# A change to a kernel

A Trainium2 kernel in raw Bass. Each change is traced through the code before it is run; then its result is given, and at the end why.

## The inputs

From the reference program:

~~~python
kernel_name = 'mk_recurrent_d1_jaxref_r8_1667d9'
~~~

The reference program's inputs, by name, type and shape:

~~~text
L0_attn_hidden_states: float32 [2, 1024, 256]
L0_attn_in_proj_w: float32 [1344, 256]
L0_attn_conv_w: float32 [768, 4]
L0_attn_conv_b: float32 [768]
L0_attn_dt_bias: float32 [64]
L0_attn_A_log: float32 [64]
L0_attn_D: float32 [64]
L0_attn_norm_w: float32 [512]
L0_attn_out_proj_w: float32 [256, 512]
L0_ffn_router_w: float32 [256, 8]
L0_ffn_gate_w: float32 [8, 256, 512]
L0_ffn_up_w: float32 [8, 256, 512]
L0_ffn_down_w: float32 [8, 512, 256]
~~~

## The kernel

This version passes the check below. Parts that the changes do not touch are left out, as marked.

~~~python
from contextlib import ExitStack
import concourse.bass as bass
import numpy as np
from concourse import mybir
FP32 = mybir.dt.float32
I32 = mybir.dt.int32
U32 = mybir.dt.uint32
ALU = mybir.AluOpType
ACT = mybir.ActivationFunctionType
AX = mybir.AxisListType
P = 128
BATCH, SEQ, DM = 2, 1024, 256
DIN, HEADS, HD, NST, KC = 512, 64, 8, 128, 4
EXPERTS, DFF = 8, 512
EPS = 1e-5
TOK = BATCH * SEQ
TILES = TOK // P
TB = SEQ // P
GT = 4
GROUPS = TILES // GT
GW = GT * P
QB = TB // GT
DK = DM // P
HB = DIN // P
XB = HB + 2
LEVELS = 7
PAIRS = LEVELS // 2
TOP, SUF = PAIRS, PAIRS + 1
XSLOTS = SUF + 1
RW_X = DIN + HEADS
WIDE = 3
KF = DFF // P
NT = TILES + EXPERTS - 1
WE = DK * DFF * 2 + KF * DM
RW = HEADS + EXPERTS
XW = DM + 2
FXN = 4
WSLOTS = 2
FIN = 3
LAST = FIN * GT
RING_A, RING_D = 3, 5
C_ID, C_SUM, C_ONE, C_TRI = 0, 1, XSLOTS + 1, XSLOTS + 2
C_MASK = C_TRI + 1
C_REACH = C_MASK + PAIRS + 1
N_CONST = C_REACH + 5
V_BIAS, V_ALOG, V_D = 0, HEADS, 2 * HEADS
LOG1P_DEGREE = 8
FACTORS = LOG1P_DEGREE // 2
def times(lev, bit):
    return [t for t in range(P) if (t >> lev) & 1 == bit]
def sources_of(lev):
    low = times(lev, 0)
    return low if lev < WIDE else sorted(low, key=lambda t: (t % (1 << lev), t))
# ... lines 54 to 70 left out
def log1p_factors():
    cheb = np.polynomial.chebyshev.Chebyshev.interpolate(
        lambda u: np.log1p(u) / u, LOG1P_DEGREE, domain=[0, 1])
    lead = cheb.convert(kind=np.polynomial.Polynomial, domain=[0, 1], window=[0, 1]).coef[-1]
    roots = [r for r in cheb.roots() if r.imag > 0]
    assert len(roots) == FACTORS and lead > 0
    return [(s ** 0.5, -s ** 0.5 * r.real, s * r.imag ** 2)
            for r, s in zip(roots, [lead] + [1.0] * (FACTORS - 1))]
BLOCKS = HB + XB
CUT = [0, 2, 5, 8]
CHUNKS = {"rank": (1, 0), "conv": (0, 1), "flush": (0, 0), "pair": (3, 0), "head": (1, 1), "norm": (0, 0),
          "sort": (0, 0), "mid": (0, PAIRS + 3), "turn": (1, 0), "tail": (1, 0),
          "tx": (1, 0), "gu": (0, 2), "dn": (1, 0), "fy": (0, 0),
          "sum": (0, 0), "rn": (0, 0), "bring": (0, 0), "scale": (0, 0), "load": (0, 0), "fin": (0, 0), "last": (0, 0)}
ORDER = [HB + HB, HB + HB + 1, *range(HB, 2 * HB), *range(HB)]
AHEAD = 3
SORT_AT = 2
UNITS = [0, 1, 2, 2, 1, 2, 2, 1, 2, 2, 2, 2, 2, 2, 2]
TAIL_STEPS = {("tail", LAST - 1): [("rn", 0, 0), ("bring", 0, 0), ("bring", 1, 0)],
              ("head", LAST + 2): [("bring", 2, 0), ("bring", 3, 0)],
              ("tail", LAST): [("bring", 4, 0), ("bring", 5, 0)],
              ("head", LAST + 3): [("bring", 6, 0)],
              ("tail", LAST + 1): [("rn", 1, 0), *(("scale", g, 0) for g in range(FIN)),
                                   *(("load", g, 0) for g in range(FIN + 1))],
              ("tail", LAST + 2): [("rn", 2, 0)],
              ("sum", LAST + 3): [*(("fin", g, 0) for g in range(FIN)), *(("last", LAST + c, 0) for c in range(FIN))],
              ("tail", LAST + 3): [("rn", 3, 0), ("last", LAST + FIN, 0)]}
RN_TILES = [(0, LAST), (LAST, LAST + 2), (LAST + 2, LAST + 3), (LAST + 3, LAST + 4)]
def expert_unit(k):
    steps = [("tx", 0, 0)] * (k == 0)
    if k > 1:
        steps.append(("fy", k - 2, 0))
    if k < NT:
        steps.append(("gu", k, 0))
    if k + 1 < NT:
        steps.append(("tx", k + 1, 0))
    if 0 < k <= NT:
        steps.append(("dn", k - 1, 0))
    return steps
def tile_steps(t):
    u, last = t % TB, t // TB == BATCH - 1
    cut = CUT + [BLOCKS]
    ahead, early = t + 1 < TILES, u + 1 < TB
    conv = []
    if u < GT or not last:
        blocks = ORDER[cut[u % GT]:cut[u % GT + 1]]
        conv = [("conv", t // GT + 1, i) for i in blocks] + [("flush", t // GT + 1, blocks[-1])]
    done = sum(UNITS[:t])
    units = [expert_unit(k) for k in range(done, min(done + (UNITS[t] if t < len(UNITS) else 0), NT + 2))]
    steps = []
    if ahead:
        steps.append(("head", t + 1, 0))
    steps += conv[:-1] * early + [("norm", t - 1, 0)] * (u > 0) + conv[-1:] * early
    if u % GT == SORT_AT and conv:
        steps.append(("sort", t // GT + 1, 0))
    if ahead:
        steps += [("pair", t + 1, 0)] * (u % 2)
    for unit in units[:1]:
        steps += unit
    if u > 0:
        steps.append(("sum", t - 1, 0))
    steps.append(("mid", t, 0))
    if ahead:
        steps.append(("turn", t + 1, 0))
    steps += conv * (not early)
    for unit in units[1:]:
        steps += unit
    steps += [("tail", t - 1, 0)] * (u > 0)
    if not early:
        steps += [("norm", t, 0), ("sum", t, 0), ("tail", t, 0)]
    return steps
def schedule():
    first = [("conv", 0, i) for i in ORDER]
    steps = first[:5] + [("sort", 0, 0), ("rank", 0, 0)] + first[5:9] + [("pair", 0, 0)] + first[9:] + [
        ("flush", 0, ORDER[-1]), ("head", 0, 0), ("turn", 0, 0)]
    for t in range(TILES):
        for step in tile_steps(t):
            steps += [step] + TAIL_STEPS.get(step[:2], [])
    out, place, a, d = [], {}, 3 * GROUPS, 0
    for kind, t, i in steps:
        place[kind, t, i] = (a, d)
        out.append((kind, t, i, a, d))
        a, d = a + CHUNKS[kind][0], d + CHUNKS[kind][1]
    return out, place, a, d
def mixer_moe_kernel(nc, x_in, w_main, w_dr, conv_c, head_v, norm_c, w_out, w_gate, w_up, w_down,
                     consts, out):
    STEPS, AT, A_END, D_END = schedule()
    FIRST = STEPS.index(("pair", 0, 0, *AT["pair", 0, 0]))
    A_P1 = 3 * GROUPS
    FACTOR = [tuple(float(v) for v in f) for f in log1p_factors()]
    x_dram = x_in.rearrange("(t p) d -> p t d", p=P)
    xs_dram = nc.dram_tensor("x_by_expert", [NT * P, XW], FP32).ap()
    xr_dram = nc.dram_tensor("source_rows", [TILES, P, RW_X], FP32).ap()
    g_dram = nc.dram_tensor("gate_rows", [TOK + 2, DM], FP32).ap()
    o_dram = nc.dram_tensor("mixer_rows", [TOK, DM], FP32).ap()
# ... lines 166 to 169 left out
    with ExitStack() as ctx:
        def sb(name, cols, dt=FP32):
            return ctx.enter_context(nc.sbuf_tensor(name, [P, cols], dt))
        def sem(name):
            return ctx.enter_context(nc.semaphore(name))
        CONST = sb("CONST", N_CONST * P)[:, :].rearrange("p (m t) -> p m t", m=N_CONST)
        W_MAIN = sb("W_MAIN", DK * 2 * (DIN + P))[:, :].rearrange("p (k n) -> p k n", k=DK)
        W_DR = sb("W_DR", DK * RW)[:, :].rearrange("p (k n) -> p k n", k=DK)
        CONVC = sb("CONVC", XB * 5)[:, :].rearrange("p (b j) -> p b j", j=5)
        HEADV = sb("HEADV", 3 * HEADS)
        DPART = sb("DPART", 1)
        NORMC = sb("NORMC", HB)
        W_OUT = sb("W_OUT", HB * DM)[:, :].rearrange("p (b n) -> p b n", b=HB)
        DT = sb("DT", TILES * HEADS)
        DA = sb("DA", TILES * HEADS)
        PROB = sb("PROB", TILES)
        POS = sb("POS", TILES, U32)
        EXPERT_OF = sb("EXPERT_OF", NT + 1, I32)
        MHALF = sb("MHALF", TILES)
        VARS = sb("VARS", TILES)
        RNORM = sb("RNORM", TILES)
        EPSB = sb("EPSB", 1)
        EA = sb("EA", HEADS)
        ZERO = sb("ZERO", XW)[:, :]
        ARENA_COLS = 44500
        ARENA = sb("ARENA", ARENA_COLS)
        place = [0]
        def part(cols):
            at = place[0]
            place[0] += cols
            assert place[0] <= ARENA_COLS, place[0]
            return ARENA[:, at:at + cols]
        XNT_FLAT = part(DK * TOK)
        XNT = XNT_FLAT.rearrange("p (k t) -> p k t", k=DK)
        HIST = part(XB * (KC - 1)).rearrange("p (b j) -> p b j", b=XB)
        CARRY = part(XB * (KC - 1)).rearrange("p (b j) -> p b j", b=XB)
        CTERM = part(XB * (KC - 1)).rearrange("p (b j) -> p b j", b=XB)
        XBC, GATE = [], []
# ... lines 208 to 213 left out
        WEXP = part(WSLOTS * WE).rearrange("p (e c) -> p e c", e=WSLOTS)
        FX = [part(XW) for _ in range(FXN)]
        FXT = [part(DM).rearrange("p (k t) -> p k t", k=DK) for _ in range(2)]
        FT = part(DFF)
        FH = [part(DFF) for _ in range(2)]
        TZ, OC = part(DM), part(DM)
        FY = [part(DM) for _ in range(2)]
        TOKENS = part(NT).bitcast(U32)
        PB = part(NT)
        rows_at = place[0]
        XS = [part(XSLOTS * RW_X).rearrange("p (l c) -> p l c", l=XSLOTS) for _ in range(2)]
        E = part(XSLOTS * P).rearrange("p (l c h) -> p l c h", l=XSLOTS, c=2)
        ETOT = [part(P).rearrange("p (c h) -> p c h", c=2) for _ in range(2)]
        E2 = [part(XSLOTS * HEADS).rearrange("p (l h) -> p l h", l=XSLOTS) for _ in range(2)]
        GM = [part((PAIRS + 1) * P).rearrange("p (l t) -> p l t", l=PAIRS + 1) for _ in range(2)]
        GD = [part(1) for _ in range(2)]
        GJUNK = part(P)
        BC_FLAT = part(2 * PAIRS * GW)
        BC = BC_FLAT.rearrange("p (w j c n) -> p w j c n", w=2, j=PAIRS, c=GT)
        W0 = [part(P) for _ in range(2)]
        ET = [part((LEVELS + 2) * 64) for _ in range(4)]
        ETS = [part(P) for _ in range(2)]
        DAR = [part(2 * HEADS) for _ in range(2)]
        Y = [part(DIN).rearrange("p (b t) -> p b t", b=HB) for _ in range(2)]
        SQ = part(DIN).rearrange("p (b t) -> p b t", b=HB)
        SQS = GJUNK
        S = part(DIN)
        S1 = part(DIN)
        BT = [part(P) for _ in range(2)]
        O_FLAT = part(GT * DM)
        O = [O_FLAT[:, i * DM:(i + 1) * DM] for i in range(GT)]
        ZERO1 = O_FLAT[:, 0:XW]
        SPP = part(GT * HEADS)
        SPQ = part(FACTORS * GT * HEADS).rearrange("p (f c) -> p f c", f=FACTORS)
        SPB = part(FACTORS)
        place[0] = conv_end
        X = part(TILES * XW).rearrange("p (t d) -> p t d", d=XW)
        XN = X
        STATS = part(TILES * 6).rearrange("p (t s) -> p t s", t=TILES)
        MV = part(TILES * 2).rearrange("p (t s) -> p t s", t=TILES)
        VE = part(TILES)
        RS = part(TILES)
        DTR = part(TILES * RW)
        TE = TILES * EXPERTS
        SIG, R1, R2, HOT, RANK, TOTS = (part(TE) for _ in range(6))
        CUM = [part(TE), part(TE)]
        IOTA, IOTAF = part(EXPERTS), part(EXPERTS)
        IOTAT, IOTATF = part(NT * EXPERTS), part(NT * EXPERTS)
        FIRST_OF = part(TILES)
        CNTI, CNTS = part(EXPERTS).bitcast(I32), part(EXPERTS).bitcast(I32)
        CNTF, BASE128 = part(EXPERTS), part(EXPERTS)
        ENDS = [part(EXPERTS), part(EXPERTS)]
        LE = part(NT * EXPERTS)
        EXF = part(NT)
        POSF = part(TILES)
        IOTAK = part(TILES)
        assert place[0] <= rows_at, place[0]
        def rows4(flat, n):
            return flat[:, n * GT * DM:(n + 1) * GT * DM].rearrange("p (t d) -> p t d", d=DM)
        ZX, ZO = ([rows4(flat, n) for n in range(FIN)] for flat in (XNT_FLAT, CONV0_FLAT))
        LX, LG = (rows4(flat, FIN) for flat in (XNT_FLAT, CONV0_FLAT))
        ZG = [rows4(CONV0_FLAT, FIN + 1), rows4(WEXP[:, 0, :], 0), rows4(WEXP[:, 1, :], 0)]
        BANKS = [ctx.enter_context(nc.psum_tensor(f"BANK{i}", [P, 512], FP32)) for i in range(RING_A + RING_D)]
        BA, BD = BANKS[:RING_A], BANKS[RING_A:]
        def sems(names):
            return [sem(n) for n in names.split()]
        a_written, a_moved, d_written, d_moved = sems("a_written a_moved d_written d_moved")
        dve_chain, sp_chain, spq_made, spb_made = sems("dve_chain sp_chain spq_made spb_made")
        x_loaded = [sem(f"x_loaded{g}") for g in range(GROUPS)]
        ident_in, taps_in, consts_in, w_loaded, iota_made, zero_made, slots_zeroed = sems(
            "ident_in taps_in consts_in w_loaded iota_made zero_made slots_zeroed")
        var_ready, rstd_ready, xn_ready = sems("var_ready rstd_ready xn_ready")
        abs_ready, u_ready, ea_ready, da_ready, sig_ready, hot_ready = sems(
            "abs_ready u_ready ea_ready da_ready sig_ready hot_ready")
        v_ready, routed, scattered, w_out_scaled, taps_halved = sems(
            "v_ready routed scattered w_out_scaled taps_halved")
# ... lines 290 to 305 left out
        SP_OPS = FACTORS + 1
        def ident():
            return CONST[:, C_ID, :]
        def bit(ap, lev, value):
            m = 1 << lev
            return ap.rearrange("p b (q o m) -> p b q o m", o=2, m=m)[:, :, :, value, :]
        OFF, NEW = PAIRS + 1, PAIRS + 2
        def bank_of_a(n):
            return BA[n % RING_A]
        def bank_of_d(n):
            return BD[n % RING_D]
        def a_of(kind, t, j=0):
            return AT[kind, t, 0][0] + j + 1
        def d_of(kind, t, j=0):
            return AT[kind, t, 0][1] + j + 1
        def conv_of(q, i):
            return AT["conv", q, i][1] + 1
        def before(q, i):
            n = ORDER.index(i)
            return None if n == 0 or (q > 0 and n in CUT) else ORDER[n - 1]
        def nth_acc(q, i):
            return q * XB + ORDER.index(i) + 1
        def nth_tanh(q, i):
            return q * BLOCKS + ORDER.index(i) + 1
        def cols_of(t):
            return slice((t % GT) * P, (t % GT + 1) * P)
        def heads_of(ap, t, n=1):
            return ap[:, t * HEADS:(t + n) * HEADS]
        def load_gate_up(k):
            slot = k % WSLOTS
            e = nc.sync.value_load(EXPERT_OF[0:1, k:k + 1], min_val=0, max_val=EXPERTS - 1)
            for at, w in ((0, w_gate), (DK * DFF, w_up)):
                nc.sync.dma_start(WEXP[:, slot, at:at + DK * DFF].rearrange("p (k n) -> p k n", k=DK).unsqueeze(1),
                                  w[bass.ds(e, 1)].rearrange("e (k p) n -> p e k n", p=P)).then_inc(wgu_in[slot], 16)
        def load_down(k):
            slot = k % WSLOTS
            e = nc.sync.value_load(EXPERT_OF[0:1, k:k + 1], min_val=0, max_val=EXPERTS - 1)
            nc.sync.dma_start(WEXP[:, slot, 2 * DK * DFF:].rearrange("p (k n) -> p k n", k=KF).unsqueeze(1),
                              w_down[bass.ds(e, 1)].rearrange("e (k p) n -> p e k n", p=P)).then_inc(wdn_in[slot], 16)
        def load_rows(k):
            nc.sync.dma_start(FX[k % FXN].unsqueeze(1), xs_tiles[:, k:k + 1, :]).then_inc(fx_loaded[k % FXN], 16)
        @block.sync
        def _(sp):
# ... lines 349 to 365 left out
            for par, unused in enumerate((ZERO, ZERO1)):
                n = (NT + 1 - par) // 2
                sp.dma_start(xs_tiles[:, par::2, :], unused.unsqueeze(1).to_broadcast([P, n, XW])).then_inc(slots_zeroed, 16)
            def sort_rows(t):
                par = t % 2
                sp.wait_ge(a_moved, a_of("head", t))
                sp.dma_start(xr_dram[t], XS[par][:, SUF, :]).then_inc(rows_out, 16)
                sp.wait_ge(rows_out, 16 * (t + 1))
                for j in range(PAIRS):
                    if t > 1:
                        sp.wait_ge(d_moved, d_of("mid", t - 2, 1 + j))
                    for half in range(2):
                        lev = 2 * j + half
                        rows = xr_dram[t].rearrange("(q o m) c -> q o m c", o=2, m=1 << lev)[:, 0, :, :]
                        if lev >= WIDE:
                            rows = rows.rearrange("q m c -> m q c")
                        sp.dma_start(XS[par][half * 64:half * 64 + 64, j, :], rows).then_inc(rows_in[par][j], 16)
            def store_fin(g):
                sp.wait_ge(fin_made, g + 1)
                sp.dma_start(out_dram[:, g * GT:(g + 1) * GT, :], ZX[g]).then_inc(z_stored, 16)
            def store_last(t):
                sp.wait_ge(last_made, t - LAST + 1)
                sp.dma_start(out_dram[:, t:t + 1, :], LX[:, t - LAST:t - LAST + 1, :]).then_inc(z_stored, 16)
            def sp_step(kind, t, i, a, d):
                if kind == "head":
                    sort_rows(t)
                if kind == "head" and t == 0:
                    sp.wait_ge(routed, 1)
                    sp.wait_ge(scattered, 16 * TILES)
                    for k in range(WSLOTS):
                        load_rows(k)
                if kind == "head" and t == 1:
                    for k in range(WSLOTS):
                        load_gate_up(k)
                        load_down(k)
                    for k in range(WSLOTS, FXN):
                        load_rows(k)
                if kind == "tail" and t < LAST:
                    sp.wait_ge(a_moved, a_of("tail", t))
                    sp.dma_start(o_tiles[:, t:t + 1, :], O[t % GT].unsqueeze(1)).then_inc(o_stored[t % 2], 16)
                if kind == "gu" and t + WSLOTS < NT:
                    sp.wait_ge(d_written, d_of("gu", t, 1))
                    load_gate_up(t + WSLOTS)
                if kind == "dn":
                    if t + WSLOTS < NT:
                        sp.wait_ge(a_written, a_of("dn", t))
                        load_down(t + WSLOTS)
                    if t + FXN < NT:
                        sp.wait_ge(d_moved, d_of("gu", t, 1))
                        load_rows(t + FXN)
                if kind == "bring" and t <= FIN:
                    if t == 0:
                        sp.wait_ge(d_written, conv_of(GROUPS - 1, ORDER[-1]))
                    rows = x_dram[:, t * GT:(t + 1) * GT, :]
                    sp.dma_start(LX if t == FIN else ZX[t], rows).then_inc(x_back[t], 16)
                if kind == "bring" and t > FIN:
                    g = t - FIN - 1
                    if g == 0:
                        sp.wait_ge(hg_ready, LAST)
                        for par in range(2):
                            sp.wait_ge(o_stored[par], 16 * (LAST // 2))
                    sp.dma_start(ZO[g], o_tiles[:, g * GT:(g + 1) * GT, :]).then_inc(o_back[g], 16)
                if kind == "load":
                    if t == 0:
                        for par in range(2):
                            sp.wait_ge(g_scattered[par], 16 * ((NT + 1 - par) // 2))
                    g = t
                    rows = g_tiles[:, g * GT:(g + 1) * GT, :]
                    sp.dma_start(LG if g == FIN else ZG[g], rows).then_inc(g_back[g], 16)
                if kind == "last" and t == LAST:
                    for g in range(FIN):
                        store_fin(g)
                if kind == "last":
                    if t > LAST:
                        store_last(t - 1)
# ... lines 441 to 445 left out
        def _(pool):
# ... lines 447 to 460 left out
            nc.gpsimd.iota(IOTAT.bitcast(I32).rearrange("p (t e) -> p t e", e=EXPERTS),
                           pattern=[[1, NT], [0, EXPERTS]], base=0, channel_multiplier=0).then_inc(iota_made, 1)
            pool.wait_ge(iota_made, 1)
            for g in range(GROUPS):
                pool.wait_ge(var_ready, g + 1)
                nc.gpsimd.tensor_tensor(out=RS[:, g * GT:(g + 1) * GT], in0=VE[:, g * GT:(g + 1) * GT],
                                        in1=MHALF[:, 0:GT], op=ALU.pow).then_inc(rstd_ready, 1)
            pool.wait_ge(routed, 1)
            pool.wait_ge(slots_zeroed, 32)
            pool.wait_ge(xn_ready, GROUPS)
            for t in range(TILES):
                pool.indirect_dma_start(
                    out=xs_dram, out_offset=bass.IndirectOffsetOnAxis(ap=POS[:, t:t + 1], axis=0),
                    in_=XN[:, t, :], in_offset=None).then_inc(scattered, 16)
            pool.wait_ge(da_ready, 1)
            def sources(t):
                par, first = t % 2, t - t % 2
                if t > 1:
                    pool.wait_ge(x_scaled, (t - 1) * XSLOTS)
                def scaled(rows, out_slot, in_slot):
                    nc.gpsimd.tensor_tensor(
                        out=XS[par][rows, out_slot, 0:DIN].rearrange("p (a h) -> p a h", a=HD),
                        in0=E2[par][rows, out_slot, :].unsqueeze(1).to_broadcast([rows.stop, HD, HEADS]),
                        in1=XS[par][rows, in_slot, 0:DIN].rearrange("p (a h) -> p a h", a=HD),
                        op=ALU.mult).then_inc(x_scaled, 1)
                pool.wait_ge(a_moved, a_of("pair", first, 1))
                nc.gpsimd.tensor_tensor(
                    out=E2[par][:, TOP:, :], in0=E[:, TOP:, par, :],
                    in1=heads_of(DT, t).unsqueeze(1).to_broadcast([P, 2, HEADS]), op=ALU.mult).then_inc(e2_ready, 1)
                pool.wait_ge(e2_ready, 4 * t + 1)
                pool.wait_ge(a_moved, a_of("head", t))
                if t > 1:
                    pool.wait_ge(d_moved, d_of("mid", t - 2))
                scaled(slice(0, 64), TOP, SUF)
                for j in range(PAIRS):
                    pool.wait_ge(rows_in[par][j], 32 * (t // 2 + 1))
                    nc.gpsimd.tensor_tensor(
                        out=E2[par][:, j, :], in0=E[:, j, par, :], in1=XS[par][:, j, DIN:],
                        op=ALU.mult).then_inc(e2_ready, 1)
                    pool.wait_ge(e2_ready, 4 * t + 2 + j)
                    scaled(slice(0, P), j, j)
                pool.wait_ge(x_scaled, t * XSLOTS + 1)
                scaled(slice(0, P), SUF, SUF)
            def carry(q):
                pool.wait_ge(acc_made, nth_acc(q - 1, ORDER[XB - 1]))
                if q > QB:
                    pool.wait_ge(taps_done, nth_acc(q - QB, ORDER[XB - 1]))
                for j in range(KC - 1):
                    n = KC - 1 - j
                    w = CONVC[:, :, j:j + 1].to_broadcast([P, XB, n])
                    to = CARRY if j == 0 else CTERM[:, :, 0:n]
                    if j > 1:
                        pool.wait_ge(carry_chain, q // QB * 5 + 2 * j - 1)
                    nc.gpsimd.tensor_tensor(out=to, in0=HIST[:, :, j:], in1=w, op=ALU.mult).then_inc(carry_chain, 1)
                    if j > 0:
                        pool.wait_ge(carry_chain, q // QB * 5 + 2 * j)
                        nc.gpsimd.tensor_tensor(out=CARRY[:, :, 0:n], in0=CARRY[:, :, 0:n], in1=to, op=ALU.add).then_inc(carry_chain, 1)
            def pool_step(kind, t, i, a, d):
                par = t % 2
                if kind == "head" and t == 0:
                    sources(0)
                if kind == "pair" and t == 0:
                    carry(1)
                if kind == "mid" and t % TB == TB - 1 and t + 1 < TILES:
                    carry(t // GT + 2)
                if kind == "fy":
                    pool.wait_ge(token_kept, t + 1)
                    pool.wait_ge(fy_made, t + 1)
                    pool.indirect_dma_start(
                        out=g_dram, out_offset=bass.IndirectOffsetOnAxis(ap=TOKENS[:, t:t + 1], axis=0),
                        in_=FY[par], in_offset=None).then_inc(g_scattered[par], 16)
                if kind == "rn":
                    lo, hi = RN_TILES[t]
                    pool.wait_ge(a_moved, a_of("tail", hi - 1))
                    nc.gpsimd.tensor_tensor(out=RNORM[:, lo:hi], in0=VARS[:, lo:hi], in1=MHALF[:, lo:hi],
                                            op=ALU.pow).then_inc(rn_ready, 1)
                if kind == "mid":
                    q, u = t // GT, t % TB
                    pool.wait_ge(a_moved, a_of("turn", t))
                    if t > 1:
                        pool.wait_ge(a_moved, a_of("tail", t - 2))
                    nc.gpsimd.tensor_tensor(
                        out=Y[par], in0=XBC[q % 2][:, 0:HB, cols_of(t)],
                        in1=ETS[par].unsqueeze(1).to_broadcast([P, HB, P]), op=ALU.mult).then_inc(y0_ready, 1)
                    if t > 0:
                        pool.wait_ge(d_moved, d_of("mid", t - 1, NEW))
                    if u == 0:
                        zero = ZERO[:, 0:DM].unsqueeze(1).to_broadcast([P, DIN // DM, DM])
# ... lines 549 to 560 left out
        def _(act):
            def conv_copy(q, i):
                blk, bank = i - HB, bank_of_d(AT["conv", q, i][1])
                act.wait_ge(d_written, conv_of(q, i))
                ins = nc.scalar.activation(XBC[q % 2][:, blk, :], bank[:, :], ACT.Identity,
                                           scale=CONVC[:, blk, KC - 1:KC], bias=CONVC[:, blk, KC:KC + 1])
                if q % QB == 0:
                    ins = nc.scalar.activation(HIST[:, blk, :], bank[:, GW - (KC - 1):GW], ACT.Copy)
                ins.then_inc(acc_made, 1)
# ... lines 570 to 591 left out
            def conv_tanh(q, i):
                blk, bank = i - HB, bank_of_d(AT["conv", q, i][1])
                act.wait_ge(taps_done, nth_acc(q, i))
                nc.scalar.activation(bank[:, :], XBC[q % 2][:, blk, :], ACT.Tanh).then_inc(tanh_done, 1)
            def softplus_squares(g):
                if g > 0:
                    act.wait_ge(sp_chain, (g - 1) * SP_OPS + FACTORS)
                for f in range(FACTORS):
                    ins = nc.scalar.activation(SPQ[:, f, :], heads_of(DA, g * GT, GT), ACT.Square,
                                               scale=FACTOR[f][0], bias=SPB[:, f:f + 1])
                ins.then_inc(spq_made, 1)
# ... lines 603 to 635 left out
                    def spread(columns, source):
                        for c in range(2):
                            for r in range(2):
                                ins = nc.scalar.activation(ET[(t + c) % 4][r * HEADS:(r + 1) * HEADS, columns],
                                                           source[c * HEADS:(c + 1) * HEADS, :], ACT.Exp)
                        ins.then_inc(a_moved, 1)
# ... lines 642 to 726 left out
            ins.then_inc(w_out_scaled, 1)
            act.wait_ge(v_ready, 1)
            nc.scalar.activation(DA[:, :], DT[:, :], ACT.Abs).then_inc(abs_ready, 1)
            act.wait_ge(abs_ready, 1)
            nc.scalar.activation(DA[:, :], DA[:, :], ACT.Exp, scale=-1.0).then_inc(u_ready, 1)
# ... lines 732 to 737 left out
        def _(pe):
            pe.wait_ge(ident_in, 16 * 2)
            def bank_a(n):
                pe.wait_ge(a_moved, n - RING_A + 1)
                return bank_of_a(n)
            def bank_d(n):
                if n >= RING_D:
                    pe.wait_ge(d_moved, n - RING_D + 1)
                return bank_of_d(n)
            def pe_step(kind, t, i, a, d):
                par, q, u = t % 2, t // GT, t % TB
                if kind == "rank":
                    bank = bank_a(a)
                    pe.wait_ge(hot_ready, 1)
                    nc.tensor.matmul(bank[:, 0:TE], lhsT=CONST[:, C_TRI, :], rhs=HOT, start=True, stop=True)
                    nc.tensor.matmul(bank[:, TE:2 * TE], lhsT=CONST[:, C_ONE, :], rhs=HOT, start=True,
                                     stop=True).then_inc(a_written, 1)
                if kind == "conv":
                    bank = bank_d(d)
                    for k in range(DK):
                        ins = nc.tensor.matmul(
                            bank[:, :], lhsT=W_MAIN[:, k, i * P:(i + 1) * P],
                            rhs=XNT[:, k, t * GW:(t + 1) * GW], start=(k == 0), stop=(k == DK - 1))
                    ins.then_inc(d_written, 1)
                if kind == "pair":
                    pe.wait_ge(da_ready, t // 2 + 1)
                    da = DAR[t // 2 % 2]
                    def sums(bank, at, stationary, moving, cols):
                        return nc.tensor.matmul(bank[:, at:at + cols], lhsT=stationary, rhs=moving, start=True, stop=True)
                    bank = bank_a(a)
                    for slot in range(4):
                        ins = sums(bank, slot * P, CONST[:, C_SUM + slot, :], da, P)
                    ins.then_inc(a_written, 1)
                    bank = bank_a(a + 1)
                    sums(bank, 0, CONST[:, C_SUM + SUF, :], da, P)
                    sums(bank, P, CONST[:, C_ONE, :], da, P)
                    sums(bank, 2 * P, da, CONST[:, C_REACH + 4, 0:64], 64).then_inc(a_written, 1)
                    sums(bank_a(a + 2), 0, da, CONST[:, C_REACH:C_REACH + 4, :].rearrange("p m t -> p (m t)"),
                         4 * P).then_inc(a_written, 1)
                if kind == "head":
                    pe.wait_ge(d_moved, conv_of(q, ORDER[XB - 1]))
                    pe.wait_ge(bc_sorted, q + 1)
                    bank = bank_d(d)
# ... lines 781 to 855 left out
                if kind == "dn":
# ... lines 857 to 860 left out
                    for j in range(KF):
                        at = 2 * DK * DFF + j * DM
                        ins = nc.tensor.matmul(bank[:, 0:DM], lhsT=FH[par][:, j * P:(j + 1) * P],
                                               rhs=WEXP[:, slot, at:at + DM], start=(j == 0), stop=(j == KF - 1))
                    ins.then_inc(a_written, 1)
            for g in range(GROUPS):
                pe.wait_ge(xn_ready, g + 1)
                for h in range(2):
                    if g > 0:
                        pe.wait_ge(a_moved, g * 3 + h - 2)
                    for c in range(2):
                        for k in range(DK):
                            ins = nc.tensor.transpose(BA[h][:, c * DM + k * P:c * DM + (k + 1) * P],
                                                      XN[:, g * GT + 2 * h + c, k * P:(k + 1) * P], ident())
                    ins.then_inc(a_written, 1)
                pe.wait_ge(a_moved, g * 3 + 2)
                for c in range(GT):
                    for k in range(DK):
                        at = (g * GT + c) * P
                        ins = nc.tensor.matmul(BA[2][:, c * RW:(c + 1) * RW], lhsT=XNT[:, k, at:at + P],
                                               rhs=W_DR[:, k, :], start=(k == 0), stop=(k == DK - 1))
                ins.then_inc(a_written, 1)
                if g == 1:
                    pe.wait_ge(w_loaded, 16)
                if g > 0:
                    pe_step(*STEPS[g - 1])
            for s in STEPS[AHEAD:5]:
                pe_step(*s)
            pe.wait_ge(consts_in, 16 * 6)
            for s in STEPS[5:]:
                pe_step(*s)
        @block.vector
        def _(dve):
            chain = [0]
            def link(ins):
                chain[0] += 1
                ins.then_inc(dve_chain, 1)
                dve.wait_ge(dve_chain, chain[0])
            def tt(out, a, b, op):
                return nc.vector.tensor_tensor(out=out, in0=a, in1=b, op=op)
            def variances(g):
# ... lines 902 to 923 left out
            def by_expert(ap):
                return ap.rearrange("p (t e) -> p t e", e=EXPERTS)
            def over_tiles(ap):
                return ap.unsqueeze(1).to_broadcast([P, TILES, EXPERTS])
            def over_experts(ap):
                return ap.unsqueeze(2).to_broadcast([P, TILES, EXPERTS])
            def softplus(g, k):
                dt, u = heads_of(DT, g * GT, GT), heads_of(DA, g * GT, GT)
                if k == 0:
                    dve.wait_ge(spq_made, g + 1)
                else:
                    dve.wait_ge(sp_chain, g * SP_OPS + k)
                if k < FACTORS:
                    ins = nc.vector.scalar_tensor_tensor(out=SPP, in0=SPQ[:, k, :], scalar=FACTOR[k][2],
                                                         in1=u if k == 0 else SPP, op0=ALU.add, op1=ALU.mult)
                else:
                    ins = nc.vector.scalar_tensor_tensor(out=dt, in0=dt, scalar=0.0, in1=SPP, op0=ALU.max, op1=ALU.add)
                ins.then_inc(sp_chain, 1)
            def rates(n):
                dve.wait_ge(sp_chain, (n // 2 + 1) * SP_OPS)
                tt(DAR[n % 2].rearrange("p (c h) -> p c h", c=2), heads_of(DT, 2 * n, 2).rearrange("p (c h) -> p c h", c=2),
                   EA[:, :].unsqueeze(1).to_broadcast([P, 2, HEADS]), ALU.mult).then_inc(da_ready, 1)
            def first_softplus(n):
                if n == 0:
                    dve.wait_ge(ea_ready, 2)
                if n < SP_OPS:
                    softplus(0, n)
                elif n < SP_OPS + 2:
                    rates(n - SP_OPS)
# ... lines 953 to 970 left out
            def conv_silu(q, i):
                bank = bank_of_d(AT["conv", q, i][1])
                dve.wait_ge(tanh_done, nth_tanh(q, i))
                if i < HB:
                    half, other, to = GATE[q % 2][:, i, :], bank[:, :], GATE[q % 2][:, i, :]
                else:
                    half, other, to = bank[:, :], XBC[q % 2][:, i - HB, :], XBC[q % 2][:, i - HB, :]
                nc.vector.scalar_tensor_tensor(out=to, in0=half, scalar=1.0, in1=other,
                                               op0=ALU.add, op1=ALU.mult).then_inc(d_moved, 1)
            def dve_step(kind, t, i, a, d):
# ... lines 981 to 999 left out
                if kind == "mid":
                    dve.wait_ge(a_moved, a_of("turn", t))
                    def z_of(c):
                        n = P if c else 64
                        return bank_of_d(d + c)[:, 0:HB * n].rearrange("p (b n) -> p b n", b=HB)
                    def scale(c):
                        dve.wait_ge(d_written, d + c + 1)
                        z, at = z_of(c), (c - 1) * P if c else (LEVELS - 1) * 64
                        n = z.shape[2]
                        tt(z, z, ET[t % 4][:, at:at + n].unsqueeze(1).to_broadcast([P, HB, n]),
                           ALU.mult).then_inc(p_chain, 1)
# ... lines 1011 to 1023 left out
                    def extra(k):
                        later = t // GT + 1
                        if later < GROUPS:
                            if t % GT == 0:
                                softplus(later, k)
                            if t % 2 == 1 and k == SP_OPS - 1:
                                rates(2 * later + t % GT // 2)
                    P_TILE = PAIRS + 2
# ... lines 1032 to 1075 left out
                if kind == "fy":
# ... lines 1077 to 1079 left out
                    nc.vector.scalar_tensor_tensor(out=FY[par], in0=TZ, scalar=1.0, in1=OC,
                                                   op0=ALU.add, op1=ALU.mult).then_inc(fy_made, 1)
                if kind == "fin":
                    dve.wait_ge(o_scaled, t + 1)
                    dve.wait_ge(g_back[t], 16)
                    dve.wait_ge(x_back[t], 16)
                    tt(ZG[t], ZO[t], ZG[t], ALU.mult).then_inc(fin_chain, 1)
                    dve.wait_ge(fin_chain, t + 1)
                    tt(ZX[t], ZX[t], ZG[t], ALU.add).then_inc(fin_made, 1)
                if kind == "last":
                    c = t - LAST
# ... lines 1091 to 1095 left out
                    dve.wait_ge(last_chain, c + 1)
                    tt(LX[:, c, :], LX[:, c, :], LG[:, c, :], ALU.add).then_inc(last_made, 1)
            dve.wait_ge(taps_in, 16)
            nc.vector.tensor_scalar(CONVC, CONVC, 0.5, None, ALU.mult).then_inc(taps_halved, 1)
            dve.wait_ge(iota_made, 1)
            nc.vector.tensor_copy(XN[:, :, DM:DM + 1], IOTAK.bitcast(I32).unsqueeze(2))
            link(nc.vector.tensor_copy(IOTAF, IOTA.bitcast(I32)))
            link(nc.vector.tensor_copy(IOTATF, IOTAT.bitcast(I32)))
            for s in STEPS[:AHEAD]:
                dve_step(*s)
            dve.wait_ge(sig_ready, 1)
            link(nc.vector.tensor_scalar_add(SIG, SIG, 1.0))
            link(nc.vector.reciprocal(SIG, SIG))
            link(nc.vector.reduce_max(PROB[:, :], by_expert(SIG), AX.X))
            nc.vector.tensor_scalar(XN[:, :, DM + 1:XW], PROB[:, :].unsqueeze(2), 0.25, None, ALU.mult)
            link(tt(by_expert(R1), by_expert(SIG), over_experts(PROB[:, :]), ALU.is_equal))
            link(tt(by_expert(R2), by_expert(R1), over_tiles(IOTAF), ALU.mult))
            link(nc.vector.tensor_reduce(FIRST_OF, by_expert(R2), AX.X, ALU.min))
            tt(by_expert(HOT), over_tiles(IOTAF), over_experts(FIRST_OF), ALU.is_equal).then_inc(hot_ready, 1)
            dve.wait_ge(a_moved, A_P1)
            dve.wait_ge(consts_in, 16 * 6)
            by_head = DTR.rearrange("p (t c) -> p t c", c=RW)[:, :, 0:HEADS]
            tt(DT[:, :].rearrange("p (t h) -> p t h", h=HEADS), by_head,
               HEADV[:, V_BIAS:V_BIAS + HEADS].unsqueeze(1).to_broadcast([P, TILES, HEADS]), ALU.add).then_inc(v_ready, 1)
            dve_step(*STEPS[AHEAD])
            rank = AT["rank", 0, 0][0]
            dve.wait_ge(a_written, rank + 1)
            nc.vector.tensor_copy(RANK, bank_of_a(rank)[:, 0:TE])
            nc.vector.tensor_copy(TOTS, bank_of_a(rank)[:, TE:2 * TE])
            nc.vector.tensor_copy(CUM[0], bank_of_a(rank)[:, TE:2 * TE]).then_inc(a_moved, 1)
            dve.wait_ge(a_moved, rank + 1)
            src, step = 0, 1
            while step < TILES:
                n = step * EXPERTS
                nc.vector.tensor_copy(CUM[1 - src][:, 0:n], CUM[src][:, 0:n])
                link(tt(CUM[1 - src][:, n:], CUM[src][:, n:], CUM[src][:, 0:TE - n], ALU.add))
                src, step = 1 - src, step * 2
# ... lines 1133 to 1149 left out
            link(tt(R1, RANK, CUM[src], ALU.add))
            link(tt(R1, R1, TOTS, ALU.subtract))
            link(tt(by_expert(R1), by_expert(R1), over_tiles(BASE128), ALU.add))
            link(tt(R1, R1, HOT, ALU.mult))
            link(nc.vector.reduce_sum(POSF, by_expert(R1), AX.X))
            nc.vector.tensor_copy(POS[:, :], POSF).then_inc(routed, 1)
            for n, s in enumerate(STEPS[AHEAD + 1:]):
                dve_step(*s)
                if 2 < n < 7:
                    first_softplus(2 * (n - 3))
                    first_softplus(2 * (n - 3) + 1)
def kernel(**inputs):
    import concourse.bacc as bacc
    from concourse.bass_utils import run_bass_kernel_spmd
    def get(name):
        return np.ascontiguousarray(inputs[name])
    def by_p(a):
        return a.reshape(HEADS, HD, *a.shape[1:]).swapaxes(0, 1).reshape(a.shape)
    w_in = get("L0_attn_in_proj_w")
    gate, x, bc, dt = w_in[:DIN], w_in[DIN:2 * DIN], w_in[2 * DIN:2 * DIN + 2 * NST], w_in[2 * DIN + 2 * NST:]
    conv = np.concatenate([get("L0_attn_conv_w"), get("L0_attn_conv_b")[:, None]], axis=1)
    conv = np.concatenate([by_p(conv[:DIN]), conv[DIN:]])
    arrays = {
        "x": get("L0_attn_hidden_states").reshape(TOK, DM),
        "w_main": np.concatenate([by_p(gate), by_p(x), bc]).T,
        "w_dr": np.concatenate([dt.T, get("L0_ffn_router_w")], axis=1),
        "conv_c": conv.reshape(XB, P, KC + 1).transpose(1, 0, 2).reshape(P, XB * (KC + 1)),
        "head_v": np.concatenate([get("L0_attn_dt_bias"), get("L0_attn_A_log"), get("L0_attn_D")])[None],
        "norm_c": by_p(get("L0_attn_norm_w")).reshape(HB, P).T,
        "w_out": by_p(get("L0_attn_out_proj_w").T),
        "w_gate": get("L0_ffn_gate_w"),
        "w_up": get("L0_ffn_up_w"),
        "w_down": get("L0_ffn_down_w"),
        "consts": constant_matrices().reshape(P, N_CONST * P),
    }
    arrays = {n: np.ascontiguousarray(a) for n, a in arrays.items()}
    nc = bacc.Bacc("TRN2", target_bir_lowering=False, num_devices=1)
    args = [nc.dram_tensor(f"in_{n}", a.shape, FP32, kind="ExternalInput").ap() for n, a in arrays.items()]
    out = nc.dram_tensor("out_0_dram", [TOK, DM], FP32, kind="ExternalOutput").ap()
    mixer_moe_kernel(nc, *args, out)
    r = run_bass_kernel_spmd(nc, [{f"in_{n}": a for n, a in arrays.items()}], core_ids=[0])
    return r.results[0]["out_0_dram"].reshape(BATCH, SEQ, DM)
~~~

## The check

Each version is built for the chip and then run in the instruction-level simulator with its race detector on. The run must end, and the outputs must be finite and agree with the reference within bounds. A version can fail by a data race, a semaphore race, a deadlock, NaN or inf, wrong values, a read of memory that it has not written, or a refusal by the build. The simulator fills memory that was never written with NaN and refuses most reads of bytes that still belong to an earlier tile.

## Change 1, to the kernel above

~~~diff
--- before.py
+++ after.py
@@ -78,15 +78,17 @@
             for r, s in zip(roots, [lead] + [1.0] * (FACTORS - 1))]
 BLOCKS = HB + XB
 CUT = [0, 2, 5, 8]
-CHUNKS = {"rank": (1, 0), "conv": (0, 1), "flush": (0, 0), "pair": (3, 0), "head": (1, 1), "norm": (0, 0),
+CHUNKS = {"rank": (0, 1), "conv": (0, 1), "flush": (0, 0), "pair": (3, 0), "head": (1, 1), "norm": (0, 0), "scatter": (0, 0),
           "sort": (0, 0), "mid": (0, PAIRS + 3), "turn": (1, 0), "tail": (1, 0),
           "tx": (1, 0), "gu": (0, 2), "dn": (1, 0), "fy": (0, 0),
           "sum": (0, 0), "rn": (0, 0), "bring": (0, 0), "scale": (0, 0), "load": (0, 0), "fin": (0, 0), "last": (0, 0)}
 ORDER = [HB + HB, HB + HB + 1, *range(HB, 2 * HB), *range(HB)]
 AHEAD = 3
 SORT_AT = 2
-UNITS = [0, 1, 2, 2, 1, 2, 2, 1, 2, 2, 2, 2, 2, 2, 2]
-TAIL_STEPS = {("tail", LAST - 1): [("rn", 0, 0), ("bring", 0, 0), ("bring", 1, 0)],
+UNITS = [0, 0, 0] + [2] * 11 + [3]
+SCATTERS = [6, 5, 5]
+TAIL_STEPS = {**{("mid", t): [("scatter", t, 0)] for t in range(len(SCATTERS))},
+              ("tail", LAST - 1): [("rn", 0, 0), ("bring", 0, 0), ("bring", 1, 0)],
               ("head", LAST + 2): [("bring", 2, 0), ("bring", 3, 0)],
               ("tail", LAST): [("bring", 4, 0), ("bring", 5, 0)],
               ("head", LAST + 3): [("bring", 6, 0)],
@@ -141,8 +143,8 @@
     return steps
 def schedule():
     first = [("conv", 0, i) for i in ORDER]
-    steps = first[:5] + [("sort", 0, 0), ("rank", 0, 0)] + first[5:9] + [("pair", 0, 0)] + first[9:] + [
-        ("flush", 0, ORDER[-1]), ("head", 0, 0), ("turn", 0, 0)]
+    steps = first[:5] + [("sort", 0, 0)] + first[5:9] + [("pair", 0, 0)] + first[9:] + [
+        ("flush", 0, ORDER[-1]), ("head", 0, 0), ("rank", 0, 0), ("turn", 0, 0)]
     for t in range(TILES):
         for step in tile_steps(t):
             steps += [step] + TAIL_STEPS.get(step[:2], [])
@@ -156,6 +158,7 @@
                      consts, out):
     STEPS, AT, A_END, D_END = schedule()
     FIRST = STEPS.index(("pair", 0, 0, *AT["pair", 0, 0]))
+    RANK_AT = STEPS.index(("rank", 0, 0, *AT["rank", 0, 0]))
     A_P1 = 3 * GROUPS
     FACTOR = [tuple(float(v) for v in f) for f in log1p_factors()]
     x_dram = x_in.rearrange("(t p) d -> p t d", p=P)
@@ -389,13 +392,11 @@
             def sp_step(kind, t, i, a, d):
                 if kind == "head":
                     sort_rows(t)
-                if kind == "head" and t == 0:
+                if kind == "scatter" and t == len(SCATTERS) - 1:
                     sp.wait_ge(routed, 1)
                     sp.wait_ge(scattered, 16 * TILES)
                     for k in range(WSLOTS):
                         load_rows(k)
-                if kind == "head" and t == 1:
-                    for k in range(WSLOTS):
                         load_gate_up(k)
                         load_down(k)
                     for k in range(WSLOTS, FXN):
@@ -465,13 +466,15 @@
                 pool.wait_ge(var_ready, g + 1)
                 nc.gpsimd.tensor_tensor(out=RS[:, g * GT:(g + 1) * GT], in0=VE[:, g * GT:(g + 1) * GT],
                                         in1=MHALF[:, 0:GT], op=ALU.pow).then_inc(rstd_ready, 1)
-            pool.wait_ge(routed, 1)
-            pool.wait_ge(slots_zeroed, 32)
-            pool.wait_ge(xn_ready, GROUPS)
-            for t in range(TILES):
-                pool.indirect_dma_start(
-                    out=xs_dram, out_offset=bass.IndirectOffsetOnAxis(ap=POS[:, t:t + 1], axis=0),
-                    in_=XN[:, t, :], in_offset=None).then_inc(scattered, 16)
+            def scatter(part):
+                if part == 0:
+                    pool.wait_ge(routed, 1)
+                    pool.wait_ge(slots_zeroed, 32)
+                    pool.wait_ge(xn_ready, GROUPS)
+                for t in range(sum(SCATTERS[:part]), sum(SCATTERS[:part + 1])):
+                    pool.indirect_dma_start(
+                        out=xs_dram, out_offset=bass.IndirectOffsetOnAxis(ap=POS[:, t:t + 1], axis=0),
+                        in_=XN[:, t, :], in_offset=None).then_inc(scattered, 16)
             pool.wait_ge(da_ready, 1)
             def sources(t):
                 par, first = t % 2, t - t % 2
@@ -519,6 +522,8 @@
                 par = t % 2
                 if kind == "head" and t == 0:
                     sources(0)
+                if kind == "scatter":
+                    scatter(t)
                 if kind == "pair" and t == 0:
                     carry(1)
                 if kind == "mid" and t % TB == TB - 1 and t + 1 < TILES:
@@ -747,11 +752,11 @@
             def pe_step(kind, t, i, a, d):
                 par, q, u = t % 2, t // GT, t % TB
                 if kind == "rank":
-                    bank = bank_a(a)
+                    bank = bank_d(d)
                     pe.wait_ge(hot_ready, 1)
                     nc.tensor.matmul(bank[:, 0:TE], lhsT=CONST[:, C_TRI, :], rhs=HOT, start=True, stop=True)
                     nc.tensor.matmul(bank[:, TE:2 * TE], lhsT=CONST[:, C_ONE, :], rhs=HOT, start=True,
-                                     stop=True).then_inc(a_written, 1)
+                                     stop=True).then_inc(d_written, 1)
                 if kind == "conv":
                     bank = bank_d(d)
                     for k in range(DK):
@@ -884,10 +889,10 @@
                     pe.wait_ge(w_loaded, 16)
                 if g > 0:
                     pe_step(*STEPS[g - 1])
-            for s in STEPS[AHEAD:5]:
+            for s in STEPS[AHEAD:FIRST]:
                 pe_step(*s)
             pe.wait_ge(consts_in, 16 * 6)
-            for s in STEPS[5:]:
+            for s in STEPS[FIRST:]:
                 pe_step(*s)
         @block.vector
         def _(dve):
@@ -1103,6 +1108,17 @@
             link(nc.vector.tensor_copy(IOTATF, IOTAT.bitcast(I32)))
             for s in STEPS[:AHEAD]:
                 dve_step(*s)
+            dve.wait_ge(a_moved, A_P1)
+            dve.wait_ge(consts_in, 16 * 6)
+            by_head = DTR.rearrange("p (t c) -> p t c", c=RW)[:, :, 0:HEADS]
+            tt(DT[:, :].rearrange("p (t h) -> p t h", h=HEADS), by_head,
+               HEADV[:, V_BIAS:V_BIAS + HEADS].unsqueeze(1).to_broadcast([P, TILES, HEADS]), ALU.add).then_inc(v_ready, 1)
+            dve_step(*STEPS[AHEAD])
+            for n, s in enumerate(STEPS[AHEAD + 1:RANK_AT]):
+                dve_step(*s)
+                if n > 1:
+                    first_softplus(2 * (n - 2))
+                    first_softplus(2 * (n - 2) + 1)
             dve.wait_ge(sig_ready, 1)
             link(nc.vector.tensor_scalar_add(SIG, SIG, 1.0))
             link(nc.vector.reciprocal(SIG, SIG))
@@ -1112,18 +1128,12 @@
             link(tt(by_expert(R2), by_expert(R1), over_tiles(IOTAF), ALU.mult))
             link(nc.vector.tensor_reduce(FIRST_OF, by_expert(R2), AX.X, ALU.min))
             tt(by_expert(HOT), over_tiles(IOTAF), over_experts(FIRST_OF), ALU.is_equal).then_inc(hot_ready, 1)
-            dve.wait_ge(a_moved, A_P1)
-            dve.wait_ge(consts_in, 16 * 6)
-            by_head = DTR.rearrange("p (t c) -> p t c", c=RW)[:, :, 0:HEADS]
-            tt(DT[:, :].rearrange("p (t h) -> p t h", h=HEADS), by_head,
-               HEADV[:, V_BIAS:V_BIAS + HEADS].unsqueeze(1).to_broadcast([P, TILES, HEADS]), ALU.add).then_inc(v_ready, 1)
-            dve_step(*STEPS[AHEAD])
-            rank = AT["rank", 0, 0][0]
-            dve.wait_ge(a_written, rank + 1)
-            nc.vector.tensor_copy(RANK, bank_of_a(rank)[:, 0:TE])
-            nc.vector.tensor_copy(TOTS, bank_of_a(rank)[:, TE:2 * TE])
-            nc.vector.tensor_copy(CUM[0], bank_of_a(rank)[:, TE:2 * TE]).then_inc(a_moved, 1)
-            dve.wait_ge(a_moved, rank + 1)
+            rank = AT["rank", 0, 0][1]
+            dve.wait_ge(d_written, rank + 1)
+            nc.vector.tensor_copy(RANK, bank_of_d(rank)[:, 0:TE])
+            nc.vector.tensor_copy(TOTS, bank_of_d(rank)[:, TE:2 * TE])
+            nc.vector.tensor_copy(CUM[0], bank_of_d(rank)[:, TE:2 * TE]).then_inc(d_moved, 1)
+            dve.wait_ge(d_moved, rank + 1)
             src, step = 0, 1
             while step < TILES:
                 n = step * EXPERTS
@@ -1153,11 +1163,8 @@
             link(tt(R1, R1, HOT, ALU.mult))
             link(nc.vector.reduce_sum(POSF, by_expert(R1), AX.X))
             nc.vector.tensor_copy(POS[:, :], POSF).then_inc(routed, 1)
-            for n, s in enumerate(STEPS[AHEAD + 1:]):
+            for s in STEPS[RANK_AT + 1:]:
                 dve_step(*s)
-                if 2 < n < 7:
-                    first_softplus(2 * (n - 3))
-                    first_softplus(2 * (n - 3) + 1)
 def kernel(**inputs):
     import concourse.bacc as bacc
     from concourse.bass_utils import run_bass_kernel_spmd
~~~

### Trace

1. The diff, in order.
 - `CHUNKS`: rank goes from (1,0) to (0,1), and `scatter` is added with no chunks.
 - `UNITS` is `[0,0,0]+[2]*11+[3]`, `SCATTERS` is `[6,5,5]`, and a scatter step follows mids 0 to 2.
 - `schedule`: rank moves to between head 0 and turn 0. `RANK_AT` is new.
 - SP: the first loads into FX and WEXP move to scatter 2.
 - Pool: the 16 indirect DMAs over XN, POS and xs_dram are split in three, with the waits on `routed`, `slots_zeroed` and `xn_ready` in part 0.
 - PE: rank uses a D bank and `d_written`. The `consts_in` wait moves to FIRST.
 - DVE: v_ready, the early convs and the softplus come before SIG/HOT/rank. The rank copies increment `d_moved`.

2. The schedule by hand. Steps 0-4 are conv (d 0-4), 5 sort, 6-9 conv (d 5-8), 10 pair (a 12-14), 11 conv (d 9), 12 flush, 13 head (a 15, d 10), 14 rank (d 11), 15 turn (a 16). FIRST=10 and RANK_AT=14. `A_P1` is 12, and the prologue uses a 0-11, so pair at a=12 is contiguous. Printed readers go through `AT`, so the shift carries over.

3. Does PE need a constant too early? `STEPS[AHEAD:FIRST]` is steps 3-9, conv and sort only. Conv uses W_MAIN and XNT, and `pe.wait_ge(w_loaded, 16)` stands at g==1. Pair and rank (C_TRI, C_ONE) come after `consts_in` 96. Closed.

4. Can PE and DVE block each other at rank? PE rank takes `bank_d(11)`, which waits `d_moved` 7. Convs 0-6 are moved by DVE before RANK_AT, and flush 12 ends the lag. PE then waits `hot_ready`, which DVE gives after steps 4-13. Those need `d_written` up to 11, from PE head at step 13, ahead of rank. PE pair waits `da_ready` 1, treated next. No cycle in the printed lines.

5. Softplus trips. The new n counts from STEPS[4]: n=2 is STEPS[6] (conv 5) and calls first_softplus(0), (1); n=3 calls 2, 3; n=4 calls 4 and 5, so rates(0); n=5 calls 6, so rates(1), and 7. All of this is before the pair step at n=6. The old n=3 was STEPS[7], also conv 5, so alignment with ACT's convs is kept. Later arguments 8 to 15 fall past `elif n < SP_OPS + 2` (7), as the argument 7 did; the text after that branch is left out. v_ready is now given before STEPS[3] and before SIG, so ACT's `v_ready` wait opens earlier.

6. Is `d_moved` in order? DVE waits for rank+1=12. Ten convs and head 0 must be counted first. The conv increments are printed in `conv_silu`. Head's increment is in left-out dve_step lines. If it belongs to the head step, the count is 11 before rank and 12 after its last copy. Bank 11%5=1 held chunk 6, moved by then. Two starts in one bank write disjoint columns 0:128 and 128:256 with nothing accumulating, so clearing the written bits is harmless.

7. The scratch overlay. From conv_end, WEXP takes 0-6144 and FX 6144-7176. X takes 0-4128, DTR 4288-5440, SIG to TOTS 5440-6208, and the last piece, IOTAK, ends near 7151. So XN and the routing scratch lie under WEXP and FX only. Can a load overwrite live scratch? The new block waits `routed` 1 and `scattered` 256 before any `load_rows`, `load_gate_up` or `load_down`. `routed` follows the last POSF read, and 256 means every XN read has landed. Were conv_end placed before the second conv buffer, its tile 0 writes would hit XN; those lines are left out. The sizes give about 44402 columns of 44500 with two conv buffers. The name conv_end suggests after both, but the page does not prove it.

8. Does SP hang at scatter 2? SP has issued sort_rows(0) to (3) by then, since head 3 precedes mid 2 in tile 2. Pool reaches scatter 2 after its own mid 2, whose sources need rows up to tile 3. The Pool parts are t=0-5, 6-10, 11-15, a total of 16, giving 256. No expert step is in tiles 0-2. Unit 0 (tx 0, gu 0, tx 1) is in tile 3, after the loads are issued. Closed.

9. Units. NT=23 needs NT+2=25 units: 22+3=25. Tile 14 has done=22 and runs 22, 23, 24. fy 22 lies in unit 24, before tail 13, where the load step waits on `g_scattered` 12 and 11 times 16. dn 22 is in unit 23. The loads of ZG[1] and ZG[2] into WEXP therefore follow the last dn. Closed.

10. Waits moved away from Pool's start. `xn_ready` and `routed` guard only the scatter. ZERO is read by Pool in mid 0, now before `slots_zeroed`. SP sources its zero DMAs from ZERO, presumably after `zero_made`, and its later sort_rows(0) gives `rows_in`, which Pool's sources(0) waits on before mid 0. That path orders the memset, provided SP's left-out wait stands there.

11. ZERO1 is `O_FLAT[:, 0:XW]`, so it aliases O[0] and two columns of O[1]. The zeroing DMA reads it, and `slots_zeroed` shows its end. Before, Pool took that wait ahead of sources(0), so everything downstream was ordered. Now Pool takes it after its mid 0. Tail 0 writes O[0] in tile 1, after mid 1 on each engine. Pool's mid 1 (`y0_ready`, state work) follows scatter 0, but whether PE or the writer of O depends on it before tail 0 lies in left-out act_step, pe_step, dve_step and pool_step lines. The Trainium skill's DMA page says only the full semaphore count proves completion, so issue order alone gives no help. This stays an open possible race. In time the DMA ends long before.

12. Scatter reads of POS and XN: POS is written by the copy that increments `routed`, and XN's probability column is written earlier on DVE. Rows in xs_dram are zeroed first, by `slots_zeroed` 32, and loaded after `scattered` 256. Splitting changes no order there.

13. Weighing. Counts, banks, aliases of WEXP/FX and the unit total all close. The riskiest access is the first load over the XN scratch, closed by `sp.wait_ge(scattered, 16 * TILES)`. What remains is the O_FLAT ordering of step 11, possible but not shown, and head's place in `d_moved`. The forecast is a pass, with a data race as the leading alternative.

Verdict before the run: it passes the check (chance of passing: 70 in 100).

### Result

The version passed the check. It also gave the right result on a Trainium2 chip.

## Why change 1 passed

A near version failed with a semaphore race:

~~~text
SemaphoreRace: DVE (I-4756) increments semaphore 101:a_moved from 16 to 17 and is not ordered after SP (I-70)'s wait for it >= 16, which can be met by Activation (I-1808) (incremented it to 16) and also by this update: on hardware the wait may pass after either.
~~~

From that version to this one:

~~~diff
--- before.py
+++ after.py
@@ -79,5 +79,5 @@
 BLOCKS = HB + XB
 CUT = [0, 2, 5, 8]
-CHUNKS = {"rank": (1, 0), "conv": (0, 1), "flush": (0, 0), "pair": (3, 0), "head": (1, 1), "norm": (0, 0), "scatter": (0, 0),
+CHUNKS = {"rank": (0, 1), "conv": (0, 1), "flush": (0, 0), "pair": (3, 0), "head": (1, 1), "norm": (0, 0), "scatter": (0, 0),
           "sort": (0, 0), "mid": (0, PAIRS + 3), "turn": (1, 0), "tail": (1, 0),
           "tx": (1, 0), "gu": (0, 2), "dn": (1, 0), "fy": (0, 0),
@@ -753,9 +753,9 @@
                 par, q, u = t % 2, t // GT, t % TB
                 if kind == "rank":
-                    bank = bank_a(a)
+                    bank = bank_d(d)
                     pe.wait_ge(hot_ready, 1)
                     nc.tensor.matmul(bank[:, 0:TE], lhsT=CONST[:, C_TRI, :], rhs=HOT, start=True, stop=True)
                     nc.tensor.matmul(bank[:, TE:2 * TE], lhsT=CONST[:, C_ONE, :], rhs=HOT, start=True,
-                                     stop=True).then_inc(a_written, 1)
+                                     stop=True).then_inc(d_written, 1)
                 if kind == "conv":
                     bank = bank_d(d)
@@ -1129,10 +1129,10 @@
             link(nc.vector.tensor_reduce(FIRST_OF, by_expert(R2), AX.X, ALU.min))
             tt(by_expert(HOT), over_tiles(IOTAF), over_experts(FIRST_OF), ALU.is_equal).then_inc(hot_ready, 1)
-            rank = AT["rank", 0, 0][0]
-            dve.wait_ge(a_written, rank + 1)
-            nc.vector.tensor_copy(RANK, bank_of_a(rank)[:, 0:TE])
-            nc.vector.tensor_copy(TOTS, bank_of_a(rank)[:, TE:2 * TE])
-            nc.vector.tensor_copy(CUM[0], bank_of_a(rank)[:, TE:2 * TE]).then_inc(a_moved, 1)
-            dve.wait_ge(a_moved, rank + 1)
+            rank = AT["rank", 0, 0][1]
+            dve.wait_ge(d_written, rank + 1)
+            nc.vector.tensor_copy(RANK, bank_of_d(rank)[:, 0:TE])
+            nc.vector.tensor_copy(TOTS, bank_of_d(rank)[:, TE:2 * TE])
+            nc.vector.tensor_copy(CUM[0], bank_of_d(rank)[:, TE:2 * TE]).then_inc(d_moved, 1)
+            dve.wait_ge(d_moved, rank + 1)
             src, step = 0, 1
             while step < TILES:
~~~

The easiest break is rank's completion count after the move. Head 0 has a = 15, so SP's `sp.wait_ge(a_moved, a_of("head", t))` waits for 16, which Activation supplies. In the near version rank still took an A chunk, a = 16, and DVE made the increment to 17. PE's `bank_a(16)` waits only for `a_moved` 14, and no printed DVE wait reaches 16 first. DVE's increment could therefore supply SP's sixteenth count before Activation had finished head, and SP would copy `XS[par][:, SUF, :]` early. The message names exactly this pair.

This version gives rank D chunk 11 and ends its copies with `.then_inc(d_moved, 1)`. The printed `d_moved` increments, in `conv_silu` and rank, are DVE's own, so no second engine is seen to fill another's count. Head's D increment is in left-out lines.

In the passing kernel rank had a = 12 and also incremented `a_moved`. There DVE first executed `dve.wait_ge(a_moved, A_P1)` with A_P1 = 12, so all earlier increments were in before its own.

The rule comes from the message: a wait must not be satisfiable by a different, unordered increment.

The trace in hindsight. The forecast was right. Steps 4 and 6 came nearest to deciding it: rank at d = 11, PE's wait for `d_moved` 7, DVE's wait for 12. They tested counts and cycles but never asked which engine makes each increment, nor why `a_moved` would be unsafe after head, so the main risk closed only partly. Recounted and correct: 44402 columns, scratch ending at 7151, 25 units, scatter ranges 0-5, 6-10, 11-15.

Step 6 rested on left-out lines for head's increment, step 7 on the place of conv_end, step 10 on SP's `zero_made` wait, step 11 on the order before tail 0. The pass with the race detector on leaves no reported race for step 11's O_FLAT doubt; the ordering line itself stays unseen.

To carry over. When a step whose completion is counted by one engine moves among steps counted on the same semaphore by another, check that the engine has already waited for every lower count, or that its increment comes after each wait for a lower count, and in either case that the other engine's next increments come after its own; or put the step on a semaphore whose increments are ordered with its own.
